# A change to a kernel

A Trainium2 kernel in raw Bass. Each change is traced through the code before it is run; then its result is given, and at the end why.

## The inputs

From the reference program:

~~~python
kernel_name = 'mk_vit_tower_d1_tok_img1024_r4_2e0b2f'
~~~

The reference program's inputs, by name, type and shape:

~~~text
x: float32 [16, 3, 96, 96]
L0_tok_W: float32 [256, 768]
L0_tok_b: float32 [256]
L0_tok_cls_token: float32 [1, 1, 256]
L0_tok_pos_embedding: float32 [1, 37, 256]
L0_attn_wq: float32 [256, 256]
L0_attn_wk: float32 [64, 256]
L0_attn_wv: float32 [64, 256]
L0_attn_wo: float32 [256, 256]
L0_ffn_w_router: float32 [256, 8]
L0_ffn_wi: float32 [8, 256, 1024]
L0_ffn_wo: float32 [8, 1024, 256]
~~~

## The kernel

This version passes the check below. Parts that the changes do not touch are left out, as marked.

~~~python
from contextlib import ExitStack
import numpy as np
import concourse.bass as bass
from concourse import mybir
F32 = mybir.dt.float32
BF16 = mybir.dt.bfloat16
I32 = mybir.dt.int32
U32 = mybir.dt.uint32
ALU = mybir.AluOpType
ACT = mybir.ActivationFunctionType
AX = mybir.AxisListType
P = 128
B, C, IMG, PATCH, D = 16, 3, 96, 16, 256
GRID = IMG // PATCH
S = GRID * GRID + 1
SP = S + 2
N = B * S
NC = -(-N // P)
LAST = N - (NC - 1) * P
KP = C * PATCH * PATCH // P
KD = D // P
NKV, GS, HD = 4, 4, 16
GT = NKV * S
MS = 2 * S
GV = NKV * (HD + 1)
IG = 2
NG = B // IG
BH = B // 2
HALF = N // 2
E, F, TOPK = 8, 1024, 2
FC = F // P
CAP = 192
CR = CAP // 2
WIDTHS = (128, 152, CAP)
BLOCKS = -(-N // CAP)
EROWS = BLOCKS * CAP
EPS = 1e-5
NEG = -1e30
def most_tiles_over():
    best = np.zeros(N * TOPK + 1, int)
    for _ in range(E):
        nxt = best.copy()
        for extra in range(1, BLOCKS):
            need = CAP * extra + 1
            nxt[need:] = np.maximum(nxt[need:], best[:-need] + extra)
        best = nxt
    return int(best[-1])
OVER = most_tiles_over()
OVER += OVER % 2
T_END = E + OVER
ROWS = E * EROWS + (OVER + 1) * CAP
DW = D + 16
EXTRA = {
# ... lines 54 to 65 left out
CHUNK_BANK = [7, 7, 0, 1, 7]
C_IDENT = 0
C_AMASK = C_IDENT + P
C_GMASK = C_AMASK + GT
C_VMASK = C_GMASK + NKV
C_UPPER = C_VMASK + 2 * NKV
C_EXPERT = C_UPPER + P
C_BASE = C_EXPERT + E
C_LIMIT = C_BASE + E
C_TILE = C_LIMIT + BLOCKS - 1
C_END = C_TILE + OVER
# ... lines 77 to 91 left out
def position_rows():
    n = np.arange(N)
    rows = np.zeros((3, SP, N + 2), np.float32)
    for s in range(S):
        rows[:, s, :N] = n % S == s
    rows[:, S, :N] = n % S != 0
    rows[:, S + 1, :N] = n % S == 0
    rows[1:, :, N] = -1
    rows[2:, :, N + 1] = -1
    return rows.reshape(3 * SP, N + 2)
def rows_of(c):
    return P if c < NC - 1 else LAST
def images_of(c):
    return -(-(c * P + rows_of(c)) // (IG * S))
def vit_block(nc, patches, w_tok, embeddings, wq, wk, wv, wo, w_router, wi, w2, consts, pos_rows, out):
    ctx = ExitStack()
    with ctx:
        def sb(name, shape, dt=F32):
            return ctx.enter_context(nc.sbuf_tensor(name, shape, dt))
        def sem(name):
            return ctx.enter_context(nc.semaphore(name))
        rows = nc.dram_tensor("rows", [ROWS, DW], F32, kind="Internal").ap()
        patches_sb = sb("patches_sb", [P, KP, N])
        w_tok_sb = sb("w_tok_sb", [P, KP, D])
        pos_rows_sb = sb("pos_rows_sb", [3 * SP, N + 2])
        pos_rows_bf = sb("pos_rows_bf", [3 * SP, N], BF16)
        pos_sb = sb("pos_sb", [3 * SP, D])
        pos_bf = sb("pos_bf", [3 * SP, D], BF16)
        pos_part = sb("pos_part", [3 * SP, D], BF16)
        cst = sb("cst", [P, C_END])
        wq_sb = sb("wq_sb", [P, KD, 2, P])
        wk_sb = sb("wk_sb", [P, KD, 2, NKV * HD])
        wv_sb = sb("wv_sb", [P, KD, NKV * HD])
        wo_sb = sb("wo_sb", [P, 2, D])
        wr_sb = sb("wr_sb", [P, KD, E])
        wr_mean = sb("wr_mean", [P, E])
        wr_c = sb("wr_c", [P, KD, E])
        amask = sb("amask", [P, GT], BF16)
        ident_bf = sb("ident_bf", [P, P], BF16)
        upper_bf = sb("upper_bf", [P, P], BF16)
        ones_bf = sb("ones_bf", [P, P], BF16)
        mean_of = sb("mean_of", [P, P])
        half = sb("half", [P, 1])
        spare = sb("spare", [CR, 2, DW])
        h = sb("h", [P, NC, D])
        xn = sb("xn", [P, NC, D])
        xr = sb("xr", [P, NC, TOPK, DW])
        xnT = sb("xnT", [P, KD, N])
        stats = sb("stats", [P, NC, 6])
        mv = sb("mv", [P, NC, 2])
        var = sb("var", [P, NC, 2])
        root = sb("root", [P, NC])
        newton = sb("newton", [P, NC])
        shift_n = sb("shift_n", [P, NC])
        rstd = sb("rstd", [P, NC])
        twice = sb("twice", [P, KD, B, 2, S])
        qT = sb("qT", [P, B, 2, S])
        kbd = sb("kbd", [P, B, NKV, S])
        vbd = sb("vbd", [MS, B, 2, NKV, HD + 1])
        top = sb("top", [MS, 2, 2, IG * NKV])
        prob = sb("prob", [MS, 2, 2, IG * NKV, S])
        probT = sb("probT", [MS, IG, 4 * MS])
        rsum = sb("rsum", [MS, 4 * NKV])
        ctxn = sb("ctxn", [MS, IG, 2 * NKV * HD])
        ctxT = sb("ctxT", [P, 2, N])
        best = sb("best", [P, NC, 8])
        best_at = sb("best_at", [P, NC, 8], U32)
        neg_top = sb("neg_top", [P, NC])
        ex = sb("ex", [P, NC, 8])
        den = sb("den", [P, NC])
        mask = sb("mask", [P, NC, TOPK, E])
        both = sb("both", [P, NC, E], BF16)
        base_bf = sb("base_bf", [1, E], BF16)
        place_k = sb("place_k", [P, NC, TOPK, E])
        slot_f = sb("slot_f", [P, NC, TOPK])
        slot = sb("slot", [P, NC, TOPK], I32)
        beyond = sb("beyond", [1, E, BLOCKS - 1])
        used = sb("used", [1, E])
        end = sb("end", [1, E])
        ended = sb("ended", [1, OVER, E])
        begun = sb("begun", [1, OVER, E])
        o_expert = sb("o_expert", [1, OVER])
        o_block = sb("o_block", [1, OVER])
        o_row = sb("o_row", [1, OVER])
        over_tab = sb("over_tab", [1, 2, OVER], I32)
        over_any = sb("over_any", [1, 1], I32)
        past = sb("past", [1, len(WIDTHS) - 1, E])
        width_of = sb("width_of", [1, E], I32)
        wi_sb = sb("wi_sb", [P, 2, KD, F])
        w2_sb = sb("w2_sb", [P, 2, FC, D])
        x_sb = sb("x_sb", [CR, 2, 2, DW])
        to = sb("to", [CR, 2], I32)
        row_gate = sb("row_gate", [CR, 2])
        x_T = sb("x_T", [P, KD, CAP])
        hidT = sb("hidT", [P, FC, CAP])
        yT = sb("yT", [P, KD, CAP])
        y_sb = sb("y_sb", [CR, 2, D])
        ident = cst[:, C_IDENT:C_IDENT + P]
        ps = ctx.enter_context(nc.psum_tensor("ps", [P, 8, 512], F32))
        UP, DOWN, XT, YO = 0, 4, 6, 7
        pos_in = sem("pos_in")
        patch_in = [sem(f"patch_in{k}") for k in range(KP)]
        pos_ready = sem("pos_ready")
        const_in = sem("const_in")
        attn_in = sem("attn_in")
        wi_in = [sem(f"wi_in{i}") for i in range(2)]
        w2_in = [sem(f"w2_in{i}") for i in range(2)]
        cleared = sem("cleared")
        rows_ready = sem("rows_ready")
        const_ready = sem("const_ready")
        tok_done = sem("tok_done")
        h_ready = sem("h_ready")
        stats_ready = sem("stats_ready")
        root_ready = sem("root_ready")
        xn_ready = sem("xn_ready")
        xnT_done = sem("xnT_done")
        xnT_ready = sem("xnT_ready")
        twice_ready = sem("twice_ready")
        q_done = sem("q_done")
        q_ready = sem("q_ready")
        k_done = sem("k_done")
        k_ready = sem("k_ready")
        v_done = sem("v_done")
        v_ready = sem("v_ready")
        s_done = sem("s_done")
        top_ready = sem("top_ready")
        shifted = sem("shifted")
        p_ready = sem("p_ready")
        pT_done = sem("pT_done")
        pT_ready = sem("pT_ready")
        c_done = sem("c_done")
        rsum_ready = sem("rsum_ready")
        ctxn_ready = sem("ctxn_ready")
        cT_done = sem("cT_done")
        ctxT_ready = sem("ctxT_ready")
        wo_done = sem("wo_done")
        stats2_ready = sem("stats2_ready")
        root2_ready = sem("root2_ready")
        xn2_ready = sem("xn2_ready")
        h2_ready = sem("h2_ready")
        h2T_done = sem("h2T_done")
        h2T_ready = sem("h2T_ready")
        colsum_done = sem("colsum_done")
        logits_done = sem("logits_done")
        norm_ready = sem("norm_ready")
        neg_ready = sem("neg_ready")
        ex_ready = sem("ex_ready")
        both_ready = sem("both_ready")
        rank_done = sem("rank_done")
        place_ready = sem("place_ready")
        slots_ready = sem("slots_ready")
        over_ready = sem("over_ready")
        width_ready = sem("width_ready")
        scattered = sem("scattered")
        x_in = [sem(f"x_in{i}") for i in range(2)]
        gates_ready = sem("gates_ready")
        to_ready = sem("to_ready")
        xT_done = sem("xT_done")
        xT_ready = sem("xT_ready")
        up_done = sem("up_done")
        hid_ready = sem("hid_ready")
        down_done = sem("down_done")
        yT_ready = sem("yT_ready")
        yo_done = sem("yo_done")
        y_ready = sem("y_ready")
        y_out = sem("y_out")
        gate_ready = sem("gate_ready")
        out_begun = sem("out_begun")
        step = sem("step")
        pool_step = sem("pool_step")
        block = ctx.enter_context(nc.Block())
        def over(eng):
            eng.wait_ge(over_ready, 1)
            return eng.value_load(over_any[0:1, 0:1], min_val=0, max_val=OVER) > 0
        @block.sync
        def _(sp):
            for k in range(KP):
                sp.dma_start(w_tok_sb[:, k, :], w_tok[:, k, :]).then_inc(patch_in[k], 16)
                sp.dma_start(patches_sb[:, k, :], patches[:, k, :]).then_inc(patch_in[k], 16)
            sp.dma_start(cst[:, :], consts).then_inc(const_in, 16)
            for i in range(2):
                sp.dma_start(wk_sb[:, :, i, :], wk).then_inc(attn_in, 16)
            sp.dma_start(wq_sb[:, :, :, :], wq).then_inc(attn_in, 16)
            sp.dma_start(wv_sb[:, :, :], wv).then_inc(attn_in, 16)
            sp.dma_start(wo_sb[:, :, :], wo).then_inc(attn_in, 16)
            sp.dma_start(wr_sb[:, :, :], w_router.rearrange("(k p) e -> p k e", p=P)).then_inc(attn_in, 16)
            sp.wait_ge(cleared, 1)
            sp.dma_start(rows.rearrange("(n p r) d -> p n (r d)", p=CR, r=2),
                         spare[:, :, :].rearrange("p r d -> p (r d)").unsqueeze(1)
                         .to_broadcast([CR, ROWS // CAP, 2 * DW])).then_inc(rows_ready, 16)
            def load_wi(e, i):
                sp.dma_start(wi_sb[:, i, :, :],
                             wi[bass.ds(e, 1), :, :].rearrange("a (k p) f -> p (a k) f", p=P)
                             ).then_inc(wi_in[i], 16)
            def load_w2(e, i):
                sp.dma_start(w2_sb[:, i, :, :].rearrange("p k d -> p (k d)"),
                             w2[bass.ds(e, 1), :, :].rearrange("a (p k) d -> p (a k d)", p=P)
                             ).then_inc(w2_in[i], 16)
            def load_x(row, i):
                sp.dma_start(x_sb[:, i, :, :], rows[bass.ds(row, CAP), :].rearrange("(p r) d -> p r d", r=2)
                             ).then_inc(x_in[i], 16)
            def load_tile(t, i, row, e):
                sp.wait_ge(up_done, FC // 2 * (t - 1))
                load_wi(e, i)
                sp.wait_ge(down_done, t - 1)
                load_w2(e, i)
                sp.wait_ge(xT_done, t - 1)
                sp.wait_ge(to_ready, t - 1)
                load_x(row, i)
            for i in range(2):
                load_wi(i, i)
                load_w2(i, i)
            sp.dma_start(out[N:N + CAP, :].rearrange("(p r) d -> p r d", r=2), spare[:, :, 0:D]).then_inc(out_begun, 16)
            for c in range(NC):
                n = rows_of(c)
                sp.wait_ge(h2_ready, c + 1)
                sp.dma_start(out[c * P:c * P + n, :], h[0:n, c, :]).then_inc(out_begun, 16)
            sp.wait_ge(scattered, 16 * TOPK * NC)
            for i in range(2):
                load_x(i * EROWS, i)
            with sp.Fori(1, E // 2) as k:
                for i in range(2):
                    t = 2 * k + i
                    load_tile(t, i, t * EROWS, t)
            with sp.If(over(sp)):
                with sp.Fori(E // 2, T_END // 2) as k:
                    for i in range(2):
                        t = 2 * k + i
                        e = sp.value_load(over_tab[0:1, 0, bass.ds(t - E, 1)], min_val=0, max_val=E - 1)
                        row = sp.value_load(over_tab[0:1, 1, bass.ds(t - E, 1)], min_val=0, max_val=ROWS - CAP)
                        load_tile(t, i, row, e)
                sp.wait_ge(y_out, 32 * T_END)
            sp.wait_ge(y_out, 32 * E)
        @block.gpsimd
        def _(pool):
            steps = [0]
            def chain(ins):
                steps[0] += 1
                ins.then_inc(pool_step, 1)
                pool.wait_ge(pool_step, steps[0])
            chain(pool.memset(spare[:, :, :], 0.0))
            pool.iota(spare[:, :, D:D + 1].bitcast(I32), [[1, 2], [0, 1]], base=N,
                      channel_multiplier=2).then_inc(cleared, 1)
            chain(pool.memset(xr[:, :, :, D:DW], 0.0))
            pool.iota(xr[:, :, :, D:D + 1].bitcast(I32), [[P, NC], [0, TOPK], [0, 1]], base=0,
                      channel_multiplier=1).then_inc(rows_ready, 1)
            chain(pool.memset(half[:, :], -0.5))
            def root_of(c, wanted, ready):
                n = rows_of(c)
                pool.wait_ge(wanted, c + 1)
                pool.tensor_tensor(root[0:n, c:c + 1], var[0:n, c, 0:1], half[0:n, :], ALU.pow).then_inc(ready, 1)
            def scatter(c):
                n = rows_of(c)
                pool.wait_ge(xn2_ready, c + 1)
                pool.wait_ge(gate_ready, c + 1)
                pool.wait_ge(slots_ready, c + 1)
                for j in range(TOPK):
                    pool.indirect_dma_start(
                        out=rows, out_offset=bass.IndirectOffsetOnAxis(ap=slot[0:n, c, j:j + 1], axis=0),
                        in_=xr[0:n, c, j, :], in_offset=None).then_inc(scattered, 16)
            for c in range(NC):
                root_of(c, stats_ready, root_ready)
            root_of(0, stats2_ready, root2_ready)
            pool.wait_ge(rows_ready, 16 + 1)
            scatter(0)
            root_of(1, stats2_ready, root2_ready)
            scatter(1)
            root_of(2, stats2_ready, root2_ready)
            root_of(3, stats2_ready, root2_ready)
            root_of(4, stats2_ready, root2_ready)
            scatter(2)
            scatter(3)
            scatter(4)
            def results(t):
                pool.wait_ge(y_ready, t + 1)
                if not (isinstance(t, int) and t == 0):
                    pool.wait_ge(y_out, 32 * t)
                pool.nop(nofuse=True)
                for r in range(2):
                    pool.indirect_dma_start(
                        out=out, out_offset=bass.IndirectOffsetOnAxis(ap=to[:, r:r + 1], axis=0),
                        in_=y_sb[:, r, :], in_offset=None, compute_op=ALU.add).then_inc(y_out, 16)
            pool.wait_ge(out_begun, 16 * (NC + 1))
            results(0)
            with pool.Fori(1, E) as t:
                results(t)
            with pool.If(over(pool)):
                with pool.Fori(E, T_END) as t:
                    results(t)
        @block.scalar
        def _(act):
            def first_rows(c):
                n = rows_of(c)
                act.wait_ge(tok_done, c + 1)
                act.activation(h[0:n, c, :], ps[0:n, c, 0:D], ACT.Copy).then_inc(h_ready, 1)
            def first_T(c):
                n = rows_of(c)
                act.wait_ge(xnT_done, c + 1)
                act.activation(xnT[:, :, c * P:c * P + n],
                               ps[:, 5 + c % 2, 0:KD * n].rearrange("p (k n) -> p k n", k=KD),
                               ACT.Copy).then_inc(xnT_ready, 1)
            def keys(j):
                act.wait_ge(k_done, j + 1)
                for g in range(NKV):
                    act.activation(kbd[:, BH * j:BH * j + BH, g, :],
                                   ps[:, 3 * j, 0:HALF].rearrange("p (b t) -> p b t", t=S), ACT.Copy,
                                   scale=cst[:, C_GMASK + g:C_GMASK + g + 1]).then_inc(k_ready, 1)
            def queries(j):
                for m in range(2):
                    act.wait_ge(q_done, 2 * j + m + 1)
                    act.activation(qT[:, BH * j:BH * j + BH, m, :],
                                   ps[:, (1, 4)[j] + m, 0:HALF].rearrange("p (b s) -> p b s", s=S),
                                   ACT.Copy).then_inc(q_ready, 1)
            def exps(i):
                act.wait_ge(shifted, i + 1)
                act.activation(prob[:, i % 2, :, :, :], prob[:, i % 2, :, :, :], ACT.Exp,
                               scale=HD ** -0.5).then_inc(p_ready, 1)
            def probs_out(i):
                for b in range(IG):
                    act.wait_ge(pT_done, 2 * i + b + 1)
                    act.activation(probT[:, b, :], ps[0:MS, 4 + b, 0:4 * MS], ACT.Copy).then_inc(pT_ready, 1)
            def context_out(i):
                act.wait_ge(cT_done, i + 1)
                act.activation(
                    ctxT[:, :, i * IG * S:(i + 1) * IG * S].rearrange("p m (b s) -> p b m s", s=S),
                    ps[:, 6, IG * 2 * GV:IG * 2 * GV + IG * MS].rearrange("p (b m s) -> p b m s", b=IG, m=2),
                    ACT.Copy).then_inc(ctxT_ready, 1)
            def extra(i, at):
                for stage, c in EXTRA.get((i, at), ()):
                    n = rows_of(c)
                    bank = CHUNK_BANK[c]
                    if stage == "X":
                        act.wait_ge(h2T_done, c + 1)
                        act.activation(xnT[:, :, c * P:c * P + n],
                                       ps[:, bank, D:D + KD * n].rearrange("p (k n) -> p k n", k=KD),
                                       ACT.Copy).then_inc(h2T_ready, 1)
                    if stage == "R":
                        act.wait_ge(neg_ready, c + 1)
                        act.activation(ex[0:n, c, :], best[0:n, c, :], ACT.Exp, bias=neg_top[0:n, c:c + 1],
                                       scale=rstd[0:n, c:c + 1], accum_out=den[0:n, c:c + 1]).then_inc(ex_ready, 1)
                        act.wait_ge(norm_ready, c + 1)
                        act.activation(xr[0:n, c, :, 0:D], h[0:n, c, :].unsqueeze(1).to_broadcast([n, TOPK, D]),
                                       ACT.Identity, bias=shift_n[0:n, c:c + 1],
                                       scale=rstd[0:n, c:c + 1]).then_inc(xn2_ready, 1)
            act.dma_start(pos_sb[:, :], embeddings).then_inc(pos_in, 16)
            act.dma_start(pos_rows_sb[:, :], pos_rows).then_inc(pos_in, 16)
            first_rows(0)
            first_rows(1)
            first_rows(2)
            first_rows(3)
            first_T(0)
            first_T(1)
            first_T(2)
            first_rows(4)
            act.wait_ge(const_in, 16)
            keys(0)
            queries(0)
            first_T(3)
            first_T(4)
            exps(0)
            keys(1)
            queries(1)
            probs_out(0)
            exps(1)
            for i in range(NG):
                extra(i, "a")
                if i + 1 < NG:
                    probs_out(i + 1)
                context_out(i)
                if i + 2 < NG:
                    exps(i + 2)
                extra(i, "b")
            def hidden(t):
                for q in range(FC // 2):
                    act.wait_ge(up_done, FC // 2 * t + q + 1)
                    act.activation(hidT[:, 2 * q:2 * q + 2, :],
                                   ps[:, UP + q, 0:2 * CAP].rearrange("p (k n) -> p k n", k=2),
                                   ACT.Gelu_apprx_tanh).then_inc(hid_ready, 1)
            with act.Fori(0, E) as t:
                hidden(t)
            with act.If(over(act)):
                with act.Fori(E, T_END) as t:
                    hidden(t)
        @block.vector
        def _(dve):
            steps = [0]
            def chain(ins):
                dve.wait_ge(step, counted(ins))
            def counted(ins):
                steps[0] += 1
                ins.then_inc(step, 1)
                return steps[0]
# ... lines 484 to 494 left out
            def moments(c, ready):
                n = rows_of(c)
                chain(dve.bn_stats(stats[0:n, c, :], h[0:n, c, :]))
                chain(dve.bn_aggr(mv[0:n, c, :], stats[0:n, c, :]))
                dve.tensor_scalar(var[0:n, c, 0:1], mv[0:n, c, 1:2], EPS, None, ALU.add).then_inc(ready, 1)
                dve.tensor_scalar(var[0:n, c, 1:2], mv[0:n, c, 1:2], EPS, -0.5, ALU.add, ALU.mult).then_inc(step, 1)
                steps[0] += 1
            def normalise(c, wanted, dst, src, ready):
                n = rows_of(c)
                r, w = root[0:n, c:c + 1], newton[0:n, c:c + 1]
                dve.wait_ge(wanted, c + 1)
                dve.wait_ge(step, steps[0])
                chain(dve.tensor_scalar(w, r, var[0:n, c, 1:2], r, ALU.mult, ALU.mult))
                chain(dve.tensor_scalar(rstd[0:n, c:c + 1], w, 1.5, r, ALU.add, ALU.mult))
                dve.tensor_scalar(dst, src, mv[0:n, c, 0:1], rstd[0:n, c:c + 1],
                                  ALU.subtract, ALU.mult).then_inc(ready, 1)
            def doubled(j):
                for i in range(2):
                    dve.tensor_copy(
                        twice[:, :, BH * j:BH * j + BH, i, :],
                        xnT[:, :, j * HALF:(j + 1) * HALF].rearrange("p k (b s) -> p k b s", s=S)
                    ).then_inc(twice_ready, 1)
            vmask = cst[0:MS, C_VMASK:C_VMASK + 2 * NKV].rearrange("p (q g) -> p q g", q=2)
            def values(j):
                dve.wait_ge(v_done, j + 1)
                for pair in range(2):
                    dve.tensor_tensor(
                        vbd[:, BH * j:BH * j + BH, pair, :, 0:HD],
                        ps[0:MS, 7 - j, :].rearrange("p (b g d) -> p b g d", g=NKV, d=HD),
                        vmask[:, pair, :].unsqueeze(1).unsqueeze(3).to_broadcast([MS, BH, NKV, HD]),
                        ALU.mult).then_inc(v_ready, 1)
            def first_norm(c):
                n = rows_of(c)
                normalise(c, root_ready, xn[0:n, c, :], h[0:n, c, :], xn_ready)
# ... lines 529 to 547 left out
            def shift(i):
                par = i % 2
                sc = ps[0:MS, 2 * par:2 * par + 2, 0:IG * GT].rearrange("p m (g t) -> p m g t", t=S)
                dve.wait_ge(s_done, 2 * (i + 1))
                dve.tensor_reduce(top[:, par, :, :], sc, AX.X, ALU.max).then_inc(top_ready, 1)
                dve.wait_ge(top_ready, i + 1)
                if i >= 2:
                    dve.wait_ge(pT_done, 2 * (i - 1))
                dve.tensor_tensor(prob[:, par, :, :, :], sc,
                                  top[:, par, :, :].unsqueeze(3).to_broadcast([MS, 2, IG * NKV, S]),
                                  ALU.subtract).then_inc(shifted, 1)
            def context(i):
                dve.wait_ge(c_done, i + 1)
                acc = ps[0:MS, 6, 0:IG * 2 * GV].rearrange("p (r d) -> p r d", d=HD + 1)
                dve.reciprocal(rsum[:, :], acc[:, :, HD]).then_inc(rsum_ready, 1)
                dve.wait_ge(rsum_ready, i + 1)
                dve.tensor_tensor(ctxn[:, :, :].rearrange("p b (r d) -> p (b r) d", d=HD), acc[:, :, 0:HD],
                                  rsum[:, :].unsqueeze(2).to_broadcast([MS, 4 * NKV, HD]),
                                  ALU.mult).then_inc(ctxn_ready, 1)
# ... lines 567 to 573 left out
                                          ALU.add).then_inc(h2_ready, 1)
                    if stage == "M":
                        dve.wait_ge(h2_ready, c + 1)
                        moments(c, stats2_ready)
                    if stage == "R":
                        col = slice(c, c + 1)
                        dve.wait_ge(logits_done, c + 1)
                        logits = ps[0:n, bank, 0:E]
                        found = counted(dve.max(best[0:n, c, :], logits))
                        dve.wait_ge(root2_ready, c + 1)
                        bent = counted(dve.tensor_scalar(newton[0:n, col], root[0:n, col], var[0:n, c, 1:2],
                                                         root[0:n, col], ALU.mult, ALU.mult))
                        dve.wait_ge(step, found)
                        placed = counted(dve.max_index(best_at[0:n, c, :], best[0:n, c, :], logits))
                        dve.wait_ge(step, bent)
                        scaled = counted(dve.tensor_scalar(rstd[0:n, col], newton[0:n, col], 1.5, root[0:n, col],
                                                           ALU.add, ALU.mult))
                        dve.wait_ge(step, placed)
                        masked = counted(dve.tensor_tensor(
                            mask[0:n, c, :, :],
                            cst[0:n, C_EXPERT:C_EXPERT + E].unsqueeze(1).to_broadcast([n, TOPK, E]),
                            best_at[0:n, c, 0:TOPK].unsqueeze(2).to_broadcast([n, TOPK, E]), ALU.is_equal))
                        dve.wait_ge(step, scaled)
                        dve.tensor_scalar(neg_top[0:n, col], best[0:n, c, 0:1], rstd[0:n, col], -1.0,
                                          ALU.mult, ALU.mult).then_inc(neg_ready, 1)
                        dve.wait_ge(step, masked)
                        dve.tensor_tensor(both[0:n, c, :], mask[0:n, c, 0, :], mask[0:n, c, 1, :],
                                          ALU.add).then_inc(both_ready, 1)
                        dve.tensor_scalar(shift_n[0:n, col], mv[0:n, c, 0:1], rstd[0:n, col], -1.0,
                                          ALU.mult, ALU.mult).then_inc(norm_ready, 1)
                    if stage == "K":
                        dve.wait_ge(rank_done, c + 1)
                        dve.tensor_tensor(
                            place_k[0:n, c, :, :], mask[0:n, c, :, :],
                            ps[0:n, bank, 16:16 + E].unsqueeze(1).to_broadcast([n, TOPK, E]),
                            ALU.mult).then_inc(place_ready, 1)
                        dve.wait_ge(ex_ready, c + 1)
                        turned = counted(dve.reciprocal(den[0:n, c:c + 1], den[0:n, c:c + 1]))
                        dve.wait_ge(place_ready, c + 1)
                        summed = counted(dve.tensor_reduce(slot_f[0:n, c, :], place_k[0:n, c, :, :], AX.X, ALU.add))
                        dve.wait_ge(step, turned)
                        dve.tensor_scalar(xr[0:n, c, :, D + 1], ex[0:n, c, 0:TOPK], den[0:n, c:c + 1], None,
                                          ALU.mult).then_inc(gate_ready, 1)
                        dve.wait_ge(step, summed)
                        dve.tensor_copy(slot[0:n, c, :], slot_f[0:n, c, :]).then_inc(slots_ready, 1)
            values(0)
            dve.wait_ge(xnT_ready, NC)
            doubled(1)
            shift(0)
            values(1)
            shift(1)
            dve.wait_ge(colsum_done, 1)
            chain(dve.tensor_copy(wr_mean[:, :], ps[:, 7, 0:E]))
            dve.tensor_tensor(wr_c[:, :, :], wr_sb[:, :, :], wr_mean[:, :].unsqueeze(1).to_broadcast([P, KD, E]),
                              ALU.subtract).then_inc(const_ready, 1)
            for i in range(NG):
                context(i)
                extra(i, "a")
                if i + 2 < NG:
                    shift(i + 2)
                extra(i, "b")
            count = ps[0:1, CHUNK_BANK[NC - 1], 32:32 + E]
            for w in range(len(WIDTHS) - 1):
                enough = counted(dve.tensor_scalar(past[:, w, :], count, float(WIDTHS[w]), None, ALU.is_gt))
            dve.wait_ge(step, enough)
            dve.tensor_tensor(width_of[:, :], past[:, 0, :], past[:, 1, :], ALU.add).then_inc(width_ready, 1)
            chain(dve.tensor_tensor(
                beyond[:, :, :], count.unsqueeze(2).to_broadcast([1, E, BLOCKS - 1]),
                cst[0:1, C_LIMIT:C_LIMIT + BLOCKS - 1].unsqueeze(1).to_broadcast([1, E, BLOCKS - 1]), ALU.is_gt))
            chain(dve.tensor_reduce(used[:, :], beyond[:, :, :], AX.X, ALU.add))
            chain(dve.tensor_tensor_scan(end[:, :], used[:, :], used[:, :], 0.0, ALU.add, ALU.max))
            j_of = cst[0:1, C_TILE:C_TILE + OVER]
            ends = end[:, :].unsqueeze(1).to_broadcast([1, OVER, E])
            chain(dve.tensor_tensor(ended[:, :, :], ends, j_of.unsqueeze(2).to_broadcast([1, OVER, E]), ALU.is_le))
            chain(dve.tensor_reduce(o_expert[:, :], ended[:, :, :], AX.X, ALU.add))
            chain(dve.tensor_tensor(begun[:, :, :], ended[:, :, :], ends, ALU.mult))
            chain(dve.tensor_reduce(o_block[:, :], begun[:, :, :], AX.X, ALU.max))
            chain(dve.tensor_tensor(o_block[:, :], j_of, o_block[:, :], ALU.subtract))
            chain(dve.tensor_scalar(o_block[:, :], o_block[:, :], 1.0, float(CAP), ALU.add, ALU.mult))
            chain(dve.scalar_tensor_tensor(o_row[:, :], o_expert[:, :], float(EROWS), o_block[:, :],
                                           ALU.mult, ALU.add))
            dve.tensor_scalar(over_tab[:, 0, :], o_expert[:, :], float(E - 1), None, ALU.min)
            chain(dve.tensor_copy(over_tab[:, 1, :], o_row[:, :]))
            dve.tensor_copy(over_any[:, :], end[:, E - 1:E]).then_inc(over_ready, 1)
            def rows_T(t):
                dve.wait_ge(xT_done, t + 1)
                dve.tensor_copy(x_T[:, :, :],
                                ps[:, XT, 0:KD * CAP].rearrange("p (k n) -> p k n", k=KD)).then_inc(xT_ready, 1)
            def targets(t, i):
                if not (isinstance(t, int) and t == 0):
                    dve.wait_ge(y_out, 32 * t)
                dve.tensor_copy(row_gate[:, :], x_sb[:, i, :, D + 1]).then_inc(gates_ready, 1)
                dve.tensor_copy(to[:, :], x_sb[:, i, :, D].bitcast(I32)).then_inc(to_ready, 1)
            def result(t):
                dve.wait_ge(down_done, t + 1)
                dve.tensor_copy(yT[:, :, :], ps[:, DOWN:DOWN + KD, 0:CAP]).then_inc(yT_ready, 1)
                dve.wait_ge(yo_done, t + 1)
                if not (isinstance(t, int) and t == 0):
                    dve.wait_ge(y_out, 32 * t)
                dve.wait_ge(gates_ready, t + 1)
                dve.tensor_tensor(y_sb[:, :, :], ps[0:CR, YO, :].rearrange("p (r d) -> p r d", r=2),
                                  row_gate[:, :].unsqueeze(2).to_broadcast([CR, 2, D]),
                                  ALU.mult).then_inc(y_ready, 1)
            def tile(t, i):
                rows_T(t + 1)
                targets(t, i)
                result(t)
            rows_T(0)
            tile(0, 0)
            with dve.Fori(1, E // 2) as k:
                tile(2 * k - 1, 1)
                tile(2 * k, 0)
            targets(E - 1, 1)
            result(E - 1)
            with dve.If(over(dve)):
                rows_T(E)
                tile(E, 0)
                with dve.Fori(E // 2 + 1, T_END // 2) as k:
                    tile(2 * k - 1, 1)
                    tile(2 * k, 0)
                targets(T_END - 1, 1)
                result(T_END - 1)
        @block.tensor
        def _(pe):
            def embed(c, k):
                n = rows_of(c)
                pe.matmul(ps[0:n, c, 0:D], patches_sb[:, k, c * P:c * P + n], w_tok_sb[:, k, :],
                          start=(k == 0), stop=False)
                if k == KP - 1:
                    pe.matmul(ps[0:n, c, 0:D], pos_rows_bf[:, c * P:c * P + n], pos_bf[:, :],
                              start=False, stop=True).then_inc(tok_done, 1)
            def first_T(c):
                n = rows_of(c)
                pe.wait_ge(xn_ready, c + 1)
                if c >= 2:
                    pe.wait_ge(xnT_ready, c - 1)
                for k in range(KD):
                    mm = pe.transpose(ps[:, 5 + c % 2, k * n:(k + 1) * n], xn[0:n, c, k * P:(k + 1) * P],
                                      ident[0:n, 0:n])
                mm.then_inc(xnT_done, 1)
            pe.wait_ge(const_ready, 1)
            for k in range(KP):
                pe.wait_ge(patch_in[k], 32)
                if k == KP - 1:
                    pe.wait_ge(pos_ready, 2)
                for c in range(2):
                    embed(c, k)
            for k in range(KP):
                embed(2, k)
            pe.wait_ge(const_in, 16)
            for k in range(KP):
                embed(3, k)
            first_T(0)
            first_T(1)
            for k in range(KP):
                embed(4, k)
                if k == KP // 2:
                    first_T(2)
            def project(j):
                for k in range(KD):
                    mm = pe.matmul(ps[:, 3 * j, 0:HALF], wk_sb[:, k, :, :].rearrange("p i f -> p (i f)"),
                                   xnT[:, k, j * HALF:(j + 1) * HALF], start=(k == 0), stop=(k == KD - 1))
                mm.then_inc(k_done, 1)
                for m in range(2):
                    for k in range(KD):
                        mm = pe.matmul(ps[:, (1, 4)[j] + m, 0:HALF], wq_sb[:, k, m, :],
                                       xnT[:, k, j * HALF:(j + 1) * HALF], start=(k == 0), stop=(k == KD - 1))
                    mm.then_inc(q_done, 1)
            def values(j):
                pe.wait_ge(twice_ready, 2 * (j + 1))
                for b in range(BH):
                    for k in range(KD):
                        mm = pe.matmul(ps[0:MS, 7 - j, b * NKV * HD:(b + 1) * NKV * HD],
                                       twice[:, k, BH * j + b, :, :].rearrange("p i s -> p (i s)"),
                                       wv_sb[:, k, :], start=(k == 0), stop=(k == KD - 1))
                mm.then_inc(v_done, 1)
            pe.wait_ge(attn_in, 96)
            pe.wait_ge(xnT_ready, 3)
            pe.wait_ge(h_ready, 3)
            def scores(i, m):
                for b in range(IG):
                    dst = ps[0:MS, 2 * (i % 2) + m, b * GT:(b + 1) * GT]
                    pe.matmul(dst, ident_bf[0:MS, 0:MS], amask[0:MS, :], start=True, stop=False)
                    mm = pe.matmul(
                        dst, qT[m * 64:m * 64 + 64, IG * i + b, :, :].rearrange("p m s -> p (m s)"),
                        kbd[m * 64:m * 64 + 64, IG * i + b, :, :].rearrange("p g t -> p (g t)"),
                        start=False, stop=True)
                mm.then_inc(s_done, 1)
            def probs_T(i):
                pe.wait_ge(p_ready, i + 1)
                if i >= 1:
                    pe.wait_ge(pT_ready, 2 * i)
                for b in range(IG):
                    for m in range(2):
                        for g in range(2):
                            n = (2 * m + g) * MS
                            src = prob[:, i % 2, m, b * NKV + 2 * g:b * NKV + 2 * g + 2, :]
                            mm = pe.transpose(ps[0:MS, 4 + b, n:n + MS], src.rearrange("p g t -> p (g t)"),
                                              ident[0:MS, 0:MS])
                    mm.then_inc(pT_done, 1)
            def context(i):
                if i >= 1:
                    pe.wait_ge(ctxT_ready, i)
                for b in range(IG):
                    pe.wait_ge(pT_ready, 2 * i + b + 1)
                    for m in range(2):
                        r = b * 2 + m
                        for g in range(2):
                            mm = pe.matmul(ps[0:MS, 6, r * GV:(r + 1) * GV],
                                           probT[:, b, (2 * m + g) * MS:(2 * m + g + 1) * MS],
                                           vbd[:, IG * i + b, g, :, :].rearrange("p g d -> p (g d)"),
                                           start=(g == 0), stop=(g == 1))
                mm.then_inc(c_done, 1)
            def context_T(i):
                pe.wait_ge(ctxn_ready, i + 1)
                for b in range(IG):
                    at = IG * 2 * GV + b * MS
                    mm = pe.transpose(ps[:, 6, at:at + MS], ctxn[:, b, :], ident[0:MS, 0:MS])
                mm.then_inc(cT_done, 1)
# ... lines 793 to 870 left out
            def rows_T(t, i, k):
                pe.wait_ge(x_in[i], 16 * (k + 1))
                if not (isinstance(t, int) and t == 0):
                    pe.wait_ge(xT_ready, t)
                for m in range(KD):
                    for r in range(2):
                        at = m * CAP + r * CR
                        mm = pe.transpose(ps[:, XT, at:at + CR], x_sb[:, i, r, m * P:(m + 1) * P],
                                          ident[0:CR, 0:CR])
                mm.then_inc(xT_done, 1)
            def width(e):
                return pe.value_load(width_of[0:1, bass.ds(e, 1)], min_val=0, max_val=len(WIDTHS) - 1)
            def by_width(w, product):
                if w is None:
                    product(CR)
                    return
                with pe.If(w > 1):
                    product(WIDTHS[2] // 2)
                with pe.Else():
                    with pe.If(w > 0):
                        product(WIDTHS[1] // 2)
                    with pe.Else():
                        product(WIDTHS[0] // 2)
            def up(t, i, w):
                def product(n):
                    for q in range(FC // 2):
                        if not (isinstance(t, int) and t == 0):
                            pe.wait_ge(hid_ready, FC // 2 * (t - 1) + q + 1)
                        for f in (2 * q, 2 * q + 1):
                            dst = ps[:, UP + q, (f % 2) * CAP:(f % 2 + 1) * CAP].rearrange("p (r n) -> p r n", r=2)
                            for k in range(KD):
                                mm = pe.matmul(dst[:, :, 0:n], wi_sb[:, i, k, f::FC],
                                               x_T[:, k, :].rearrange("p (r n) -> p r n", r=2)[:, :, 0:n],
                                               start=(k == 0), stop=(k == KD - 1))
                        mm.then_inc(up_done, 1)
                by_width(w, product)
            def down(t, i, w):
                def product(n):
                    for f in range(FC):
                        if f % 2 == 0:
                            pe.wait_ge(hid_ready, FC // 2 * t + f // 2 + 1)
                        for k in range(KD):
                            dst = ps[:, DOWN + k, 0:CAP].rearrange("p (r n) -> p r n", r=2)
                            mm = pe.matmul(dst[:, :, 0:n], w2_sb[:, i, f, k * P:(k + 1) * P],
                                           hidT[:, f, :].rearrange("p (r n) -> p r n", r=2)[:, :, 0:n],
                                           start=(f == 0), stop=(f == FC - 1))
                    mm.then_inc(down_done, 1)
                by_width(w, product)
            def result_T(t):
                pe.wait_ge(yT_ready, t + 1)
                if not (isinstance(t, int) and t == 0):
                    pe.wait_ge(y_ready, t)
                for r in range(2):
                    for k in range(KD):
                        at = r * D + k * P
                        mm = pe.transpose(ps[0:CR, YO, at:at + P], yT[:, k, r * CR:(r + 1) * CR], ident)
                mm.then_inc(yo_done, 1)
            def start(t, i, k, w):
                rows_T(t, i, k)
                pe.wait_ge(wi_in[i], 16 * (k + 1))
                pe.wait_ge(xT_ready, t + 1)
                up(t, i, w)
            def tile(t, i, k, k_next, sized):
                rows_T(t + 1, 1 - i, k_next)
                w = width(t) if sized else None
                pe.wait_ge(w2_in[i], 16 * (k + 1))
                down(t, i, w)
                w = width(t + 1) if sized else None
                pe.wait_ge(wi_in[1 - i], 16 * (k_next + 1))
                pe.wait_ge(xT_ready, t + 2)
                up(t + 1, 1 - i, w)
                result_T(t)
            def finish(t, i, k, w):
                pe.wait_ge(w2_in[i], 16 * (k + 1))
                down(t, i, w)
                result_T(t)
            def tiles(first, end, sized):
                tile(first, 0, first // 2, first // 2, sized)
                with pe.Fori(first // 2 + 1, end // 2) as k:
                    tile(2 * k - 1, 1, k - 1, k, sized)
                    tile(2 * k, 0, k, k, sized)
            pe.wait_ge(width_ready, 1)
            start(0, 0, 0, width(0))
            tiles(0, E, True)
            finish(E - 1, 1, E // 2 - 1, width(E - 1))
            with pe.If(over(pe)):
                start(E, 0, E // 2, None)
                tiles(E, T_END, False)
                finish(T_END - 1, 1, T_END // 2 - 1, None)
def kernel(x, L0_tok_W, L0_tok_b, L0_tok_cls_token, L0_tok_pos_embedding, L0_attn_wq, L0_attn_wk, L0_attn_wv,
           L0_attn_wo, L0_ffn_w_router, L0_ffn_wi, L0_ffn_wo):
    import concourse.bacc as bacc
    from concourse.bass_utils import run_bass_kernel_spmd
    x, w, wq, wk, wv, wo = (np.asarray(a) for a in (x, L0_tok_W, L0_attn_wq, L0_attn_wk, L0_attn_wv, L0_attn_wo))
# ... lines 965 to 967 left out
    def by_partition(a):
        return np.ascontiguousarray(a.reshape(a.shape[0] // P, P, -1).transpose(1, 0, 2))
# ... lines 970 to 973 left out
    arrays = {
        "patches": by_partition(patches), "w_tok": by_partition(w.T), "embeddings": np.tile(embeddings, (3, 1)),
# ... lines 976 to 981 left out
    args = [nc.dram_tensor(f"in_{n}", a.shape, mybir.dt.from_np(a.dtype), kind="ExternalInput").ap()
            for n, a in arrays.items()]
    out = nc.dram_tensor("out", (N + CAP, D), F32, kind="ExternalOutput").ap()
    vit_block(nc, *args, out)
    r = run_bass_kernel_spmd(nc, [{f"in_{n}": a for n, a in arrays.items()}], core_ids=[0])
    return r.results[0]["out"][:N].reshape(B, S, D)
~~~

## The check

Each version is built for the chip and then run in the instruction-level simulator with its race detector on. The run must end, and the outputs must be finite and agree with the reference within bounds. A version can fail by a data race, a semaphore race, a deadlock, NaN or inf, wrong values, a read of memory that it has not written, or a refusal by the build. The simulator fills memory that was never written with NaN and refuses most reads of bytes that still belong to an earlier tile. The race detector takes semaphore waits and drains, with what follows from them, as order. Queue order serves between TensorE's matmuls and transposes, except in the row-tile case below; on another engine it does not order a compute instruction's write after an earlier compute instruction's read, whatever the distance. It also counts as data races, when nothing orders them, two engines on one PSUM bank and 32-partition quadrant, reads included; two matmuls from different row tiles of one tiling mode into one bank and quadrant; and two Pool instructions in which different Q7 cores both read or both write the same 16 partitions, the cores being counted from each operand's start partition. A wait on an engine's compute instruction covers its earlier compute instructions. Most reads of SBUF or PSUM bytes last written under another tensor's name are refused, padding included.

## Change 1, to the kernel above

~~~diff
--- before.py
+++ after.py
@@ -180,7 +180,7 @@
         wi_sb = sb("wi_sb", [P, 2, KD, F])
         w2_sb = sb("w2_sb", [P, 2, FC, D])
         x_sb = sb("x_sb", [CR, 2, 2, DW])
-        to = sb("to", [CR, 2], I32)
+        to = sb("to", [CR, 2, 2], I32)
         row_gate = sb("row_gate", [CR, 2])
         x_T = sb("x_T", [P, KD, CAP])
         hidT = sb("hidT", [P, FC, CAP])
@@ -293,11 +293,11 @@
             def load_tile(t, i, row, e):
                 sp.wait_ge(up_done, FC // 2 * (t - 1))
                 load_wi(e, i)
-                sp.wait_ge(down_done, t - 1)
-                load_w2(e, i)
                 sp.wait_ge(xT_done, t - 1)
                 sp.wait_ge(to_ready, t - 1)
                 load_x(row, i)
+                sp.wait_ge(down_done, t - 1)
+                load_w2(e, i)
             for i in range(2):
                 load_wi(i, i)
                 load_w2(i, i)
@@ -362,22 +362,25 @@
             scatter(2)
             scatter(3)
             scatter(4)
-            def results(t):
+            def results(t, i):
                 pool.wait_ge(y_ready, t + 1)
                 if not (isinstance(t, int) and t == 0):
                     pool.wait_ge(y_out, 32 * t)
                 pool.nop(nofuse=True)
                 for r in range(2):
                     pool.indirect_dma_start(
-                        out=out, out_offset=bass.IndirectOffsetOnAxis(ap=to[:, r:r + 1], axis=0),
+                        out=out, out_offset=bass.IndirectOffsetOnAxis(ap=to[:, i, r:r + 1], axis=0),
                         in_=y_sb[:, r, :], in_offset=None, compute_op=ALU.add).then_inc(y_out, 16)
             pool.wait_ge(out_begun, 16 * (NC + 1))
-            results(0)
-            with pool.Fori(1, E) as t:
-                results(t)
+            results(0, 0)
+            with pool.Fori(1, E // 2) as k:
+                results(2 * k - 1, 1)
+                results(2 * k, 0)
+            results(E - 1, 1)
             with pool.If(over(pool)):
-                with pool.Fori(E, T_END) as t:
-                    results(t)
+                with pool.Fori(E // 2, T_END // 2) as k:
+                    results(2 * k, 0)
+                    results(2 * k + 1, 1)
         @block.scalar
         def _(act):
             def first_rows(c):
@@ -660,10 +663,12 @@
                 dve.tensor_copy(x_T[:, :, :],
                                 ps[:, XT, 0:KD * CAP].rearrange("p (k n) -> p k n", k=KD)).then_inc(xT_ready, 1)
             def targets(t, i):
+                if not (isinstance(t, int) and t < 2):
+                    dve.wait_ge(y_out, 32 * (t - 1))
                 if not (isinstance(t, int) and t == 0):
-                    dve.wait_ge(y_out, 32 * t)
+                    dve.wait_ge(y_ready, t)
                 dve.tensor_copy(row_gate[:, :], x_sb[:, i, :, D + 1]).then_inc(gates_ready, 1)
-                dve.tensor_copy(to[:, :], x_sb[:, i, :, D].bitcast(I32)).then_inc(to_ready, 1)
+                dve.tensor_copy(to[:, i, :], x_sb[:, i, :, D].bitcast(I32)).then_inc(to_ready, 1)
             def result(t):
                 dve.wait_ge(down_done, t + 1)
                 dve.tensor_copy(yT[:, :, :], ps[:, DOWN:DOWN + KD, 0:CAP]).then_inc(yT_ready, 1)
@@ -678,21 +683,24 @@
                 rows_T(t + 1)
                 targets(t, i)
                 result(t)
+            def last_tile(t):
+                targets(t, 1)
+                result(t)
             rows_T(0)
             tile(0, 0)
-            with dve.Fori(1, E // 2) as k:
-                tile(2 * k - 1, 1)
+            tile(1, 1)
+            with dve.Fori(1, E // 2 - 1) as k:
                 tile(2 * k, 0)
-            targets(E - 1, 1)
-            result(E - 1)
+                tile(2 * k + 1, 1)
+            tile(E - 2, 0)
+            last_tile(E - 1)
             with dve.If(over(dve)):
                 rows_T(E)
-                tile(E, 0)
-                with dve.Fori(E // 2 + 1, T_END // 2) as k:
-                    tile(2 * k - 1, 1)
+                with dve.Fori(E // 2, T_END // 2 - 1) as k:
                     tile(2 * k, 0)
-                targets(T_END - 1, 1)
-                result(T_END - 1)
+                    tile(2 * k + 1, 1)
+                tile(T_END - 2, 0)
+                last_tile(T_END - 1)
         @block.tensor
         def _(pe):
             def embed(c, k):
~~~

### Trace

1. The diff in order.
 - `to` becomes `[CR, 2, 2]`, 16 bytes a partition instead of 8.
 - `load_tile` moves `down_done`/`load_w2` behind `xT_done`, `to_ready`, `load_x`.
 - `results(t, i)` takes its offsets from `to[:, i, r:r + 1]`; the Pool loops go in pairs.
 - `targets` trades `y_out >= 32*t` for `y_out >= 32*(t-1)` (from t = 2) plus `y_ready >= t` (from t = 1), and writes `to[:, i, :]`.
 - The Vector loops are re-cut as (even, odd) pairs with peeled ends.

2. Constants: N = 16*37 = 592, E = 8, CAP = 192, BLOCKS = 4. In `most_tiles_over` the extras cost 193, 385 and 577 of 1184 assignments. Six singles cost 1158, two triples 1154, so OVER = 6 and T_END = 14. Both E and T_END are even.

3. Tile numbers on Vector.
 - Main part: `rows_T(0)`, `tile(0, 0)`, `tile(1, 1)`, then `Fori(1, 3)` gives (2,0),(3,1),(4,0),(5,1). `tile(6, 0)` and `last_tile(7)` follow. Each `tile(t)` makes `rows_T(t+1)`, so rows 0 to 7 occur once each, in order.
 - Overflow: `rows_T(8)`, `Fori(4, 6)` gives 8, 9, 10, 11, then 12, then `last_tile(13)`. `rows_T` runs 8 to 13. Parity agrees with i everywhere.

4. Tile numbers on Pool: `results(0, 0)`; `Fori(1, 4)` gives (1,1),(2,0),(3,1),(4,0),(5,1),(6,0); then (7,1). Overflow `Fori(4, 7)` gives (8,0) to (13,1). The half used is t % 2, the half that `targets(t, i)` writes. The tensor engine's tiles are untouched and use the same parity, with x buffers `i` and `1 - i`.

5. Can `targets(t)` overwrite offsets that an indirect DMA still needs? Half t % 2 was last used by `results(t-2)`. Its two DMAs add 16 each, and after them `y_out` stands at 32*(t-1), exactly the awaited value. For t = 2 that is 32, the end of `results(0)`. For t = 7 it is 192, the end of `results(5)`; for t = 13 it is 384, the end of `results(11)`. Tiles 0 and 1 write fresh halves. The Trainium skill's page on DMA says only the full increment means that all data has landed; here the full count of both DMAs is awaited.

6. Could increments of a later tile fill that count? `results(t-1)` executes `pool.wait_ge(y_out, 32 * t)` with its own number, so 32*(t-1), before issuing. Nothing of tile t-1 can add to `y_out` until tile t-2 is complete. The count cannot be met early, and a value between multiples of 32 belongs to one tile only.

7. Offsets before their use: `results(t, i)` waits `y_ready >= t + 1`. That increment sits on the product in `result(t)`, after the copy into `to[:, i, :]` on the same engine. The check lets a wait cover the engine's earlier instructions, so Pool sees both columns. `pool.nop(nofuse=True)` keeps its place before the DMAs.

8. `row_gate` is still single. It was protected by `y_out >= 32*t`, which implied that tile t-1's product had been read. The new line is `dve.wait_ge(y_ready, t)`: at t = 1 it waits for the product of `result(0)`, at t = 7 for that of `result(6)`. That product is its last reader, so the write after read is held by a semaphore on Vector itself. `result(t)` reads the gates after `gates_ready >= t + 1`.

9. What else did the removed wait carry? `y_sb` is rewritten in `result(t)`, which keeps its own `y_out >= 32 * t`. `yT` is rewritten after `down_done >= t + 1`. `down(t)` follows `result_T(t-1)` on the tensor queue, so those transposes have read. Nothing in `targets` touches PSUM, so bank traffic on YO, XT and DOWN keeps its waits: `y_ready >= t`, `xT_ready >= t` and `yT_ready >= t + 1` on the tensor engine.

10. `x_sb[:, i]` is read by `targets(t)` after its load: `rows_T(t)` earlier on Vector waited `xT_done >= t + 1`, and those transposes waited `x_in[i]`. For the reload, `load_tile(t)` waits `xT_done >= t - 1` and `to_ready >= t - 1`, the two readers of tile t-2. `to_ready` comes after the gate copy, so it covers that too. The moved `load_x` keeps both lines before it.

11. Weights after the reorder: `load_wi` still follows `up_done >= 4*(t-1)`, the end of up for tile t-2. `load_w2` still follows `down_done >= t - 1`, the end of down for tile t-2. The per-buffer semaphores `wi_in`, `w2_in`, `x_in` rise by 16 only after the earlier load was consumed.

12. Does the new order on sync make a cycle? `load_x(2)` needs `xT_done >= 1` and `to_ready >= 1`, given by `rows_T(0)` and `targets(0)`. `targets(0)` stands behind `rows_T(1)` on Vector, whose x was loaded up front. `load_w2(2)` then needs `down(0)`. The tensor engine reaches it after `rows_T(1)` with w2 buffer 0, already loaded. In the middle, `load_x(5)` comes after `load_w2(4)`, which needs `down(2)`; tile 2 needs only x for tiles 2 and 3. `rows_T(5)` stands in tile 4, later than `down(2)`. Progress holds.

13. Vector and Pool: `targets(t)` needs `results(t-2)`, which needs `y_ready >= t - 1` from an earlier `result`. `result(t)` needs `results(t-1)`, which needs `y_ready >= t`. All point backwards. At t = 8 in the overflow branch the count 224 comes from `results(6)`, always run. Sync's end waits, 32*14 = 448 and 256, match 14 and 8 tiles of 32.

14. Legality: `to[:, i, r:r + 1]` is a `[96, 1]` int32 offset, the form used for `slot[0:n, c, j:j + 1]`. The copy source `x_sb[:, i, :, D]` and destination `to[:, i, :]` are both `[96, 2]`. Partitions come from dim 0. SBUF grows 8 bytes a partition. The largest tensors (two of 16384, 14208, 10880 and so on) sum to about 160 KiB, below the 208 KiB usable. The guard `t < 2` sees an int only in peeled calls.

15. Left out, among others: part of the constants, `extra` and `kernel`; the change does not touch them. The riskiest new access is the early write of `to[:, i, :]` while tile t-1's DMAs may still be in flight. Those read the other half, and `dve.wait_ge(y_out, 32 * (t - 1))` closes the same half. With no fault found, the forecast is a pass.

Verdict before the run: it passes the check (chance of passing: 93 in 100).

### Result

The version passed the check.

## Why change 1 passed

A near version failed with a data race:

~~~text
RaceCondition: Single-core race (core 0)
WRITE(row_gate) without proper synchronization with prior op READ(row_gate) which is DVE instruction #202, but this WRITE is only synchronized with DVE instructions through #201.
Prior Instruction I-1020 : DVE TensorTensor wait:S[gates_ready]>=1 out=[dt.float32@y_sb_set:[[512, 96], [1, 512]]] in=[dt.float32@ps_set+3584:[[4096, 96], [1, 512]], dt.float32@row_gate_set:[[2, 96], [1, 2], [0, 256]]] op=AluOpType.mult  update:S[y_ready]++1
Current Instruction I-1023 : DVE TensorCopy out=[dt.float32@row_gate_set:[[2, 96], [1, 2]]] in=[dt.float32@x_sb_set+801:[[1088, 96], [272, 2]]]  update:S[gates_ready]++1
~~~

From that version to this one:

~~~diff
--- before.py
+++ after.py
@@ -666,4 +666,6 @@
                 if not (isinstance(t, int) and t < 2):
                     dve.wait_ge(y_out, 32 * (t - 1))
+                if not (isinstance(t, int) and t == 0):
+                    dve.wait_ge(y_ready, t)
                 dve.tensor_copy(row_gate[:, :], x_sb[:, i, :, D + 1]).then_inc(gates_ready, 1)
                 dve.tensor_copy(to[:, i, :], x_sb[:, i, :, D].bitcast(I32)).then_inc(to_ready, 1)
~~~

`row_gate` stays a single buffer while `to` gets two halves, so it is the weakest place. Before the change, `dve.wait_ge(y_out, 32 * t)` stood ahead of both copies. That count needs `results(t - 1)`, which waits `y_ready >= t`, so the product reading `row_gate` for tile t-1 was done.

The relaxed `32 * (t - 1)` reaches back only to tile t-2. That suits `to[:, i, :]`, whose half was last read by the DMAs of tile t-2. It does not suit `row_gate`, read by the product of tile t-1. The added `dve.wait_ge(y_ready, t)` waits for that product.

The near version lacks exactly this line. At t = 1 the guard `t < 2` leaves no wait in `targets` at all. The message names I-1020, the product waiting `gates_ready >= 1` and incrementing `y_ready`, and I-1023, the copy into `row_gate`. The product is DVE instruction #202, and the write is synchronized only through #201.

The deciding rule comes from the check: outside TensorE, queue order does not order a compute instruction's write after an earlier compute instruction's read. In `results`, `pool.wait_ge(y_out, 32 * t)` before each pair of DMAs after the first also keeps `32 * (t - 1)` from being reached early.

The trace in hindsight. The forecast was right. Step 8 decided it: it saw that `row_gate` is single and that `y_ready >= t` replaces what `y_out >= 32*t` implied, and the near version's message concerns that very pair. Steps 5 and 6 rightly close the offset halves: 32 at t = 2, 192 at t = 7 and 384 at t = 13 recount correctly, as do OVER = 6 and T_END = 14. The pass supports the order and progress arguments for the simulated run; whether that run entered the overflow branch is not shown. None of the closing steps rested on left-out lines. Behaviour on the chip was not run.

To carry over. When a wait is relaxed because one buffer behind it was doubled, list every other buffer that wait protected and find, for each still single, a semaphore that covers its last reader, even on the same Vector queue.
